# A change to a kernel

A Trainium2 kernel in raw Bass. Each change is traced through the code before it is run; then its result is given, and at the end why.

## The inputs

From the reference program:

~~~python
kernel_name = 'mk_conv_attn_hybrid_d4_conv_nchw128_r4_ca248a'
~~~

The reference program's inputs, by name, type and shape:

~~~text
x: float32 [16, 32, 16, 16]
L0_conv_A: float32 [16, 16]
L0_conv_Bm: float32 [16, 64]
L0_conv_Cm: float32 [64, 16]
L0_conv_D: float32 [64]
L0_conv_W_in: float32 [64, 32]
L0_conv_b_in: float32 [64]
L0_conv_W_out: float32 [32, 64]
L0_conv_b_out: float32 [32]
L0_conv_gamma: float32 [32]
L0_conv_beta: float32 [32]
L1_conv_w1: float32 [16, 32]
L1_conv_b1: float32 [16]
L1_conv_a1: float32 []
L1_conv_w2: float32 [16, 32]
L1_conv_b2: float32 [16]
L1_conv_a2: float32 []
L1_conv_wa: float32 [32, 32]
L1_conv_ba: float32 [32]
L1_conv_aa: float32 []
L2_attn_wq: float32 [32, 32]
L2_attn_wk: float32 [32, 32]
L2_attn_wv: float32 [32, 32]
L2_attn_wo: float32 [32, 32]
L2_attn_lora_A_q: float32 [8, 32]
L2_attn_lora_B_q: float32 [32, 8]
L2_attn_lora_A_k: float32 [8, 32]
L2_attn_lora_B_k: float32 [32, 8]
L2_attn_lora_A_v: float32 [8, 32]
L2_attn_lora_B_v: float32 [32, 8]
L2_ffn_W: float32 [32, 32]
L2_ffn_V: float32 [32, 32]
L2_ffn_gamma: float32 [32]
L2_ffn_beta: float32 [32]
L3_attn_fwd_in_proj: float32 [32, 164]
L3_attn_fwd_conv_w: float32 [96, 4]
L3_attn_fwd_conv_b: float32 [96]
L3_attn_fwd_A_log: float32 [4]
L3_attn_fwd_dt_bias: float32 [4]
L3_attn_fwd_D: float32 [4]
L3_attn_fwd_norm_w: float32 [64]
L3_attn_fwd_out_proj: float32 [64, 32]
L3_attn_bwd_in_proj: float32 [32, 164]
L3_attn_bwd_conv_w: float32 [96, 4]
L3_attn_bwd_conv_b: float32 [96]
L3_attn_bwd_A_log: float32 [4]
L3_attn_bwd_dt_bias: float32 [4]
L3_attn_bwd_D: float32 [4]
L3_attn_bwd_norm_w: float32 [64]
L3_attn_bwd_out_proj: float32 [64, 32]
L3_ffn_ffn_w1: float32 [33, 19, 32, 128]
L3_ffn_ffn_b1: float32 [33, 19, 128]
L3_ffn_ffn_w2: float32 [33, 19, 128, 32]
L3_ffn_ffn_b2: float32 [33, 19, 32]
L3_ffn_wq: float32 [33, 19, 32, 32]
L3_ffn_wk: float32 [33, 19, 32, 32]
L3_ffn_wv: float32 [33, 19, 32, 32]
L3_ffn_wo: float32 [33, 19, 32, 32]
L3_ffn_attn_mask: bool [33, 19]
L3_ffn_ffn_mask: bool [33, 19]
~~~

## The kernel

This version passes the check below. Parts that the changes do not touch are left out, as marked.

~~~python
from contextlib import ExitStack
import numpy as np
import concourse.bass as bass
from concourse import mybir
ALU = mybir.AluOpType
ACT = mybir.ActivationFunctionType
F32 = mybir.dt.float32
BF16 = mybir.dt.bfloat16
U32 = mybir.dt.uint32
I32 = mybir.dt.int32
AX = mybir.AxisListType.X
P = 128
B, C, T = 16, 32, 256
G = P // C
J = B // G
N = J * T
HALF = N // 2
TT = T // P
HEADS = 4
HD = C // HEADS
# ... lines 21 to 25 left out
ARENA = 31232
STATES = B * (T + 1)
BANKS = 8
STEP_BANK = HALF // B
assert BANKS * STEP_BANK == T
UNITS = 3 * B
STEPS = (4, 3, 3)
assert np.prod(STEPS) >= NB
EPS = 1e-5
MASKED = -1e30
ROWS = 2 * G * HEADS
EXP_LN = "natural_log_exp_and_others"
WEIGHTS = [
    ("ident", P), ("centre", P), ("avg_by_group", G), ("block", P), ("eps", 1), ("one", 1),
    ("L0_W_in", P), ("L0_BmT", P), ("L0_AT", P), ("L0_Cm", P), ("L0_W_outT", P),
    ("L0_D", 1), ("L0_b_in", 1), ("L0_W_inT", E2), ("L0_beta", 1), ("L0_gamma", 1), ("L0_b_out", 1),
    ("L1_w1T", P), ("L1_w2T", P), ("L1_waT", P),
    ("L1_b1", 1), ("L1_b2", 1), ("L1_ba", 1), ("L1_a1", 1), ("L1_a2", 1), ("L1_aa", 1),
    ("neg_ident", P), ("ones32", C), ("group_mask", G),
    ("L2_wqT", P), ("L2_wkT", P), ("L2_wvT", P),
    ("L2_A_q", P), ("L2_A_k", P), ("L2_A_v", P), ("L2_B_qT", P), ("L2_B_kT", P), ("L2_B_vT", P),
    ("cos", T), ("sin", T), ("head_mask", G * HEADS), ("L2_wo_by_head", C),
    ("F_WT", P), ("F_VT", P), ("F_gamma", 1), ("F_beta", 1), ("avg_g", P),
    ("M_dtW", 2 * ROWS), ("M_dt_bias", 1), ("M_A_log", 1), ("M_sign", 1),
    ("key_rows", G), ("query_ones", G), ("query_rows", HEADS), ("key_minus_ones", HEADS), ("avg_e", 2 * C),
# ... lines 51 to 65 left out
def hybrid_block(nc, x, weights, consts, w1, w2_biases, wq, wk, wv, wo, attn_mask, ffn_mask, out):
    with ExitStack() as ctx:
        def sb(name, shape, dt=F32):
            return ctx.enter_context(nc.sbuf_tensor(name, shape, dt))
# ... lines 70 to 81 left out
        ps = ctx.enter_context(nc.psum_tensor("ps", [P, 8, HALF], F32))
        wsb = sb("wsb", [P, NW])
        csb = sb("csb", [P, NC], BF16)
        def W(name, rows=P):
            at, w = COL[name]
            return wsb[0:rows, at:at + w]
# ... lines 88 to 95 left out
        X = sb("X", [P, N])
        xc = sb("xc", [P, N])
        sq = sb("sq", [P, N])
        sigma = sb("sigma", [P, J * TT * G])
        xn = sb("xn", [P, N])
# ... lines 101 to 112 left out
        oat = sb("oat", [P, N])
# ... lines 114 to 130 left out
        at = Arena()
# ... lines 132 to 136 left out
        at = Arena()
# ... lines 138 to 146 left out
        at = Arena()
# ... lines 148 to 150 left out
        wout = at(2, 2 * C)
# ... lines 152 to 158 left out
        zf = at(J, 2 * T)
        yg = at(J, 2 * T)
        decay = at(3, HALF)
        gram = at(6, HALF)
# ... lines 163 to 168 left out
        key_side = ((low(xc[:]), low(sq[:])), (low(den[:]), low(vt[:].rearrange("p a b -> p (a b)"))))
# ... lines 170 to 173 left out
        Xj = X[:].rearrange("p (j t) -> p j t", j=J)
        def halves(t):
            return [t[:, h * HALF:(h + 1) * HALF] for h in range(2)]
        def norm_tensor(pe, n):
            for h in range(2):
                pe.wait_ge(s["X ready"], n + 1)
                nc.tensor.matmul(ps[:, h, :], W("centre"), halves(X)[h], start=True, stop=True).then_inc(s["centred"], 1)
            for h in range(2):
                pe.wait_ge(s["squares"], 2 * n + h + 1)
                nc.tensor.matmul(ps[:, 6 + h, :], W("block"), halves(sq)[h], start=True, stop=True).then_inc(s["variance"], 1)
        def norm_vector(dve, n):
            for h in range(2):
                dve.wait_ge(s["1/sigma"], 2 * n + h + 1)
                nc.vector.tensor_tensor(halves(xn)[h], halves(sq)[h], ps[:, h, :], ALU.mult).then_inc(s["normalised"], 1)
        def norm_scalar(act, n):
            if n in (0, 3):
                act.preload_act_table_set(EXP_LN)
            for h in range(2):
                act.wait_ge(s["centred"], 2 * n + h + 1)
                nc.scalar.activation(halves(sq)[h], ps[:, h, :], ACT.Square, scale=C ** -0.5).then_inc(s["squares"], 1)
            for h in range(2):
                act.wait_ge(s["variance"], 2 * n + h + 1)
                nc.scalar.activation(halves(sq)[h], ps[:, 6 + h, :], ACT.Ln, bias=W("eps")).then_inc(s["log variance"], 1)
                act.wait_ge(s["log variance"], 2 * n + h + 1)
                nc.scalar.activation(halves(sq)[h], halves(sq)[h], ACT.Exp, scale=-0.5).then_inc(s["1/sigma"], 1)
        xnj = xn[:].rearrange("p (j t) -> p j t", j=J)
        def fills(n, k, g):
            return G * (BANKS * n + k) + g
        def bank_fill(pe, n, k, g, rows, w_in):
            group = slice(C * g, C * (g + 1))
            if g > 0:
                pe.wait_ge(s["bank filled"], fills(n, k, g))
            nc.tensor.matmul(ps[0:rows, k, g * P:(g + 1) * P], w_in[group, C * g:C * g + rows],
                             xnj[group, :, STEP_BANK * k:STEP_BANK * (k + 1)], start=(g == 0), stop=True, skip_group_check=True)\
                .then_inc(s["bank filled"], 1)
        def bank_out(k, g, rows, w_out):
            mm = nc.tensor.matmul(ps[C * g:C * g + C, k, 0:P], w_out, states[0:rows, g, :, STEP_BANK * k + 1:STEP_BANK * (k + 1) + 1],
                                  start=True, stop=True)
            if g == G - 1:
                mm.then_inc(s["bank out"], 1)
        def step_columns(k, rows, t):
            return ps[0:rows, k, :].rearrange("p (b t) -> p b t", t=STEP_BANK)[:, :, t]
        def recur_tensor(pe, n, rows, w_in, w_state, w_out):
            for t in range(T):
                k, r = t // STEP_BANK, t % STEP_BANK
                if r == 0 and n == 0:
                    pe.wait_ge(s["bank biased"], k + 1)
                if r == 0 and n == 1:
                    pe.wait_ge(s["bank filled"], fills(n, k, G))
# ... lines 223 to 228 left out
                if k < BANKS - 1 and r in (17, 20, 23, 26):
                    if n == 0 and k + 1 == 6 and r == 17:
                        pe.wait_ge(s["L0 skip added"], 2)
# ... lines 232 to 242 left out
        def add_bank_out(dve, n, k):
            dve.wait_ge(s["bank out"], BANKS * n + k + 1)
            cols = Xj[:, :, STEP_BANK * k:STEP_BANK * (k + 1)]
            return nc.vector.tensor_tensor(cols, cols, ps[:, k, 0:P].rearrange("p (j t) -> p j t", j=J), ALU.add)
        def gate(dve, link, d, j):
            dve.wait_ge(s["M products"], 3 * B * d + 12 * (j + 1))
            link(nc.vector.scalar_tensor_tensor(yg[:, j, :], xf[:, j, :], W(("fwd", "bwd")[d] + "_D"), ps[:, 6 + j % 2, :],
                                                ALU.mult, ALU.add))
            dve.wait_ge(s["M z"], 4 * (d + 1))
            nc.vector.tensor_tensor(yg[:, j, :], yg[:, j, :], zf[:, j, :], ALU.mult).then_inc(s["M y"], 1)
        def decay_part(link, d, part):
            rows, dst = cs[ROWS * d:ROWS * (d + 1), :, :], c3[ROWS * part:ROWS * (part + 1), :, :]
            link(nc.vector.tensor_copy(dst, rows))
            if part < 2:
                link(nc.vector.tensor_tensor(rows, rows, dst, ALU.subtract))
        def decay_operand(d, k):
            sums = c3[:, :, 1 - d:1 - d + T]
            if k < G:
                return nc.vector.tensor_scalar(key_side[d][k // 2][:, k % 2, :].rearrange("p (j t) -> p j t", j=J), sums,
                                               W("key_rows")[:, k:k + 1], W("query_ones")[:, k:k + 1], ALU.mult, ALU.add)
            h = k - G
            return nc.vector.tensor_scalar(query_side[d][:, h, :].rearrange("p (j t) -> p j t", j=J), sums,
                                           W("query_rows")[:, h:h + 1], W("key_minus_ones")[:, h:h + 1], ALU.mult, ALU.add)
        at = Arena()
# ... lines 267 to 286 left out
        def routed(name, eng, attention, feed_forward, pick=None):
# ... lines 288 to 290 left out
            op, at, use_a, use_f = (eng.alloc_register(r) for r in ("op", "block", "attention_mask", "ffn_mask"))
# ... lines 292 to 328 left out
        block = ctx.enter_context(nc.Block())
        @block.sync
        def _(sp):
            sp.dma_start(Xj, xr).then_inc(s["x loaded"], 16)
            l0 = COL["L1_w1T"][0]
            sp.dma_start(wsb[:, 0:l0], weights[:, 0:l0]).then_inc(s["L0 weights loaded"], 16)
            sp.dma_start(wsb[:, l0:], weights[:, l0:]).then_inc(s["weights loaded"], 16)
            sp.dma_start(csb[:], consts).then_inc(s["consts loaded"], 16)
            sp.dma_start(masks[:, 0, :], attn_mask.rearrange("(a n) o -> a (n o)", a=1)).then_inc(s["masks loaded"], 16)
            sp.dma_start(masks[:, 1, :], ffn_mask.rearrange("(a n) o -> a (n o)", a=1)).then_inc(s["masks loaded"], 16)
            sp.wait_ge(s["M weights"], 1)
            sp.wait_ge(s["normalised"], 8)
            for i in range(K):
# ... lines 342 to 348 stand in the diff
                                 .to_broadcast([G, C, C])).then_inc(s["R attention weights"], 16)
            def feed_forward(i, op, n, step):
                at = (bass.ds(i, 1), bass.ds(op, 1))
                sp.wait_ge(s["R weights taken"], n + 1)
                sp.dma_start(arriving[:, 0:HID], w1[at[0], at[1], :, :].rearrange("a b c d -> (a b) c d").to_broadcast([G, C, HID]))\
                    .then_inc(s["R weights"], 16)
                sp.dma_start(arriving[:, HID:], w2_biases[at[0], at[1], :, :].rearrange("a b c d -> (a b c) d"))\
                    .then_inc(s["R weights"], 16)
            routed("sync", sp, attention, feed_forward)
            for h in range(2):
                sp.wait_ge(s["X final"], h + 1)
                sp.dma_start(out.rearrange("(j g) c h w -> (g c) j (h w)", g=G)[:, 2 * h:2 * h + 2, :], Xj[:, 2 * h:2 * h + 2, :])\
                    .then_inc(s["stored"], 16)
            sp.wait_ge(s["stored"], 32)
        @block.tensor
        def _(pe):
# ... lines 365 to 368 left out
            pe.wait_ge(s["L0 z bias"], 1)
# ... lines 370 to 372 left out
            norm_tensor(pe, 0)
            pe.wait_ge(s["L0 weights"], 1)
            pe.wait_ge(s["normalised"], 2)
            for g in range(G):
                bank_fill(pe, 0, 0, g, NS, u_w[:])
            for h in range(2):
                nc.tensor.matmul(ps[:, 6 + h, :], g2[:], halves(xn)[h], start=True, stop=True).then_inc(s["L0 skip"], 1)
# ... lines 380 to 384 left out
            pe.wait_ge(s["gn done"], 1)
            for i, w in enumerate(("L1_w2T", "L1_w1T", "L1_waT")):
                for h in range(2):
                    nc.tensor.matmul(ps[:, 2 * i + h, :], W(w), halves(xn)[h], start=True, stop=True).then_inc(s["L1 proj"], 1)
# ... lines 389 to 428 left out
            norm_tensor(pe, 1)
            pe.wait_ge(s["L2 weights"], 1)
            pe.wait_ge(s["normalised"], 4)
            for i, w in enumerate((wqkv[:, 1, :], wrot[:, 1, :], wqkv[:, 0, :], wrot[:, 0, :])):
                for h in range(2):
                    mm = nc.tensor.matmul(ps[:, 2 * i + h, :], w, halves(xn)[h], start=True, stop=True)
                mm.then_inc(s["L2 proj"], 1)
            pe.wait_ge(s["L2 rotated"], 1)
            for jt in range(J * TT):
                mm = nc.tensor.matmul(ps[:, jt // 4, (jt % 4) * P:(jt % 4 + 1) * P], xn[:, jt * P:(jt + 1) * P], wqkv[:, 2, :],
# ... lines 439 to 444 left out
            for u in range(UNITS + 5):
                if u < UNITS:
# ... lines 447 to 452 left out
                    bank = ps[:, part, :]
                    if part == 0:
                        nc.tensor.matmul(bank, CB("identb"), CB("mask_above").unsqueeze(1).to_broadcast([P, HEADS, P]),
                                         start=True, stop=False)
                        for h in range(HEADS):
                            mm = nc.tensor.matmul(bank[:, h * P:(h + 1) * P], q[:, j, 0:P], kz[:, g * HEADS + h, j, 0:P],
                                                  start=False, stop=(h == HEADS - 1))
                    else:
                        for h in range(2):
                            nc.tensor.matmul(bank[:, h * T:(h + 1) * T], q[:, j, P:T],
                                                  kz[:, g * HEADS + 2 * (part - 1) + h, j, :], start=(h == 0), stop=False)
                        mm = nc.tensor.matmul(bank.rearrange("p (h k) -> p h k", h=2)[:, :, P:T], CB("identb"),
# ... lines 465 to 475 left out
                if u >= 5 and (u - 5) % 3 == 0 and (u - 5) // 3 < B:
# ... lines 477 to 479 left out
                    if b >= 2:
                        pe.wait_ge(s["L2 added"], b - 1)
# ... lines 482 to 488 left out
                if u >= 7 and (u - 7) % 3 == 0:
                    b = (u - 7) // 3
                    pe.wait_ge(s["L2 attended"], b + 1)
                    nc.tensor.matmul(ps[C * (b % G):C * (b % G) + C, 6 + b % 2, T:2 * T], W("L2_wo_by_head"),
                                     oat[:, (b % G) * T:(b % G + 1) * T], start=True, stop=True).then_inc(s["L2 out"], 1)
            norm_tensor(pe, 2)
            pe.wait_ge(s["normalised"], 6)
            for h in range(2):
                nc.tensor.matmul(ps[:, 4 + h, :], W("F_WT"), halves(xn)[h], start=True, stop=True).then_inc(s["F proj"], 1)
# ... lines 498 to 503 left out
            norm_tensor(pe, 3)
            pe.wait_ge(s["normalised"], 8)
            for h in range(2):
                mm = nc.tensor.matmul(ps[0:2 * ROWS, 4 + h, :], W("M_dtW"), halves(xn)[h], start=True, stop=True)
            mm.then_inc(s["M dt proj"], 1)
            def project_x(d):
                off = (K - 1) * d
                for gp in range(2):
                    for h in range(2):
                        for gl in range(2):
                            mm = nc.tensor.matmul(ps[E2 * gl:E2 * (gl + 1), 2 * gp + h, :], wx[:, d, :],
                                                  xs[:, 2 * h:2 * h + 2, 2 * gp + gl, off:off + T], start=True, stop=True)
                        mm.then_inc(s["M x proj"], 1)
            def project_z(d):
                for gp in range(2):
                    for h in range(2):
                        nc.tensor.matmul(ps[:, 2 * gp + h, :], W(("fwd", "bwd")[d] + "_z")[:, gp * P:(gp + 1) * P], halves(xn)[h],
                                         start=True, stop=True).then_inc(s["M z proj"], 1)
            def project_out(d):
                pe.wait_ge(s["M squares"], J * (d + 1))
                for bank, lhs, rhs, done in ((4, W("avg_e"), zf, s["M mean squares"]), (6, wout[:, d, :], yg, s["M out"])):
                    for h in range(2):
                        for gp in range(2):
# ... lines 527 to 532 stand in the diff
            pe.wait_ge(s["M z"], 4)
            project_x(0)
            pe.wait_ge(s["M dt"], 1)
            for jt in range(J * TT):
                mm = nc.tensor.matmul(ps[:, 6, jt * 2 * ROWS:(jt + 1) * 2 * ROWS], drow[0:2 * ROWS, 3, jt * P:(jt + 1) * P],
                                      W("ident", 2 * ROWS)[:, 0:2 * ROWS], is_transpose=True, start=True, stop=True)
            mm.then_inc(s["M dt turned"], 1)
            for d in range(2):
                off = (K - 1) * d
                if d == 1:
                    pe.wait_ge(s["M decay"], 3 * B)
                    project_x(1)
                    project_out(0)
                pe.wait_ge(s["M x"], 4 * (d + 1))
                for jt in range(J * TT):
                    for gp in range(2):
                        c0 = gp * T + (jt % TT) * P
                        mm = nc.tensor.matmul(ps[:, jt // 2, (2 * (jt % 2) + gp) * P:(2 * (jt % 2) + gp + 1) * P],
# ... lines 551 to 553 left out
                for i in range(2):
                    if d == 1:
                        pe.wait_ge(s["M mean squares saved"] if i == 0 else s["M out saved"], 2 if i == 0 else 1)
# ... lines 557 to 572 left out
                for n in range(3 * B + 4):
                    if n < 3 * B:
# ... lines 575 to 589 left out
                        if n % 4 == 0:
                            if n < 8:
                                pe.wait_ge(s["M B split"], G * d + (2 if n == 0 else 4))
                            if n >= 8:
                                pe.wait_ge(s["M gram"], 3 * B * d + n - 4)
# ... lines 595 to 601 left out
                    if n >= 5 and n % 2 == 1:
# ... lines 603 to 607 left out
                        last = part == (d if tt_ == 0 else 2)
                        if m % 12 == 0 and 4 * d + j >= 2:
                            pe.wait_ge(s["M y"], 4 * d + j - 1)
                        pe.wait_ge(s["M gram"], 3 * B * d + m + 2)
                        c0 = (b % G // 2) * T + tt_ * P
                        for i in range(2):
                            for one in range(2):
                                g = (b + one) % G
                                for pair in range(2):
                                    h = 2 * pair + i
                                    rows = slice(E2 * one + C * pair, E2 * one + C * (pair + 1))
                                    mm = nc.tensor.matmul(ps[rows, 6 + j % 2, c0:c0 + P], xdt[:, j * TT + st_, g, h, :],
                                                          gram[:, (m + one) % 6, h * P:(h + 1) * P],
# ... lines 621 to 629 stand in the diff
                        mm = nc.tensor.matmul(ps[:, 2 * m + h, :], wbd[:, m, :], halves(xn)[h], start=True, stop=True)
                    mm.then_inc(s["R proj"], 1)
                pe.wait_ge(s["R copied"], n * 3 + 3)
                for jt in range(J * TT):
                    mm = nc.tensor.matmul(ps[:, 6 + jt // 4, (jt % 4) * P:(jt % 4 + 1) * P], oat[:, jt * P:(jt + 1) * P],
                                          W("ident"), is_transpose=True, start=True, stop=True)
                mm.then_inc(s["R values turned"], 1)
# ... lines 637 to 651 left out
                for b in range(B + 1):
# ... lines 653 to 667 left out
                    if b >= 1:
                        j, g = (b - 1) // G, (b - 1) % G
                        pe.wait_ge(s["R exp"], n * B + b)
                        for kt in range(TT):
                            pk = prob[:, (b - 1) % 2, kt * T:(kt + 1) * T]
                            cols = slice((j % 2) * T, (j % 2 + 1) * T)
                            nc.tensor.matmul(ps[C * g:C * g + C, 4 + j // 2, cols], vt[:, j * TT + kt, C * g:C * g + C], pk,
                                             start=(kt == 0), stop=(kt == TT - 1))
                            mm = nc.tensor.matmul(ps[C * g:C * g + C, 6 + j // 2, cols], W("ones32"), pk,
# ... lines 677 to 679 left out
                for h in range(2):
                    mm = nc.tensor.matmul(ps[:, h, :], wbd[:, 3, :], halves(oat)[h], start=True, stop=True)
                mm.then_inc(s["R attention out"], 1)
                pe.wait_ge(s["R attention written"], n + 1)
            def feed_forward(i, op, n, step):
                pe.wait_ge(s["R weights taken"], n + 2)
                nc.tensor.matmul(ps[:, 7, 0:1], w1s[0:C, :], xn[0:C, 0:1], start=True, stop=True).then_inc(s["R first hidden"], 1)
# ... lines 687 to 692 stand in the diff
                        pe.wait_ge(s["op picked"], step + 1)
                    nc.tensor.matmul(ps[:, k, :], w1s[rows, :], halves(xn)[h][rows, :], start=True, stop=True)\
                        .then_inc(s["R hidden"], 1)
                for h in range(2):
                    for name in ("R relu scalar", "R relu vector"):
                        pe.wait_ge(s[name], n * 4 + (2 * h + 2))
                    for g in range(G):
# ... lines 700 to 702 left out
        @block.scalar
        def _(act):
            norm_scalar(act, 0)
# ... lines 706 to 709 left out
            nc.scalar.activation(rstd[:], mv[:, :, 1], ACT.Ln, bias=W("eps")).then_inc(s["gn log"], 1)
            act.wait_ge(s["gn log"], 1)
            nc.scalar.activation(rstd[:], rstd[:], ACT.Exp, scale=-0.5).then_inc(s["gn sigma"], 1)
            for i, bias in enumerate(("L1_b2", "L1_b1", "L1_ba")):
                act.wait_ge(s["L1 proj"], 2 * i + 2)
                nc.scalar.activation(pr[:, i, :], ps[:, 2 * i:2 * i + 2, :].rearrange("p a b -> p (a b)"), ACT.Identity,
                                     bias=W(bias)).then_inc(s["L1 biased"], 1)
            for b in range(B + 2):
                if b < B:
# ... lines 719 to 721 left out
                    for qt in range(TT):
                        ins = nc.scalar.activation(by_query1[:, b % 3, qt * T:(qt + 1) * T], ps[:, b % 3, qt * T:(qt + 1) * T], ACT.Exp,
                                                   bias=softmax1[:, b % 3, 1, qt:qt + 1], accum_out=softmax1[:, b % 3, 2, qt:qt + 1])
# ... lines 725 to 734 left out
            norm_scalar(act, 1)
            act.wait_ge(s["L2 rotated"], 1)
            def keys_scalar(g):
                for h in range(HEADS):
                    gh = g * HEADS + h
                    ins = nc.scalar.activation(kz[:, gh, :, :].rearrange("p j t -> p (j t)"), qk[:, 1, :], ACT.Copy,
                                               scale=W("head_mask")[:, gh:gh + 1])
# ... lines 742 to 745 left out
            for u in range(UNITS + 2):
                if u == 1:
                    keys_scalar(2)
                if u < UNITS:
# ... lines 750 to 753 left out
                    for h in range(heads):
                        ins = nc.scalar.activation(by_query[:, u % 3, h * width:(h + 1) * width],
                                                   ps[:, u % 3, h * width:(h + 1) * width], ACT.Exp,
                                                   bias=softmax[:, u % 3, 1, h:h + 1], scale=HD ** -0.5,
# ... lines 758 to 765 left out
            norm_scalar(act, 2)
            act.wait_ge(s["F variance"], 1)
            nc.scalar.activation(fst[:, 3:4], fst[:, 3:4], ACT.Ln, bias=W("eps")).then_inc(s["F log"], 1)
            act.wait_ge(s["F log"], 1)
            nc.scalar.activation(fst[:, 3:4], fst[:, 3:4], ACT.Exp, scale=-0.5).then_inc(s["F sigma"], 1)
            act.preload_act_table(ACT.Sigmoid)
            recur_scalar(act, 1, C, ACT.Sigmoid)
            norm_scalar(act, 3)
            rows = 2 * ROWS
            act.wait_ge(s["M dt steps"], 1)
            nc.scalar.activation(drow[0:rows, 1, :], drow[0:rows, 1, :], ACT.Exp).then_inc(s["M dt exp"], 1)
            nc.scalar.activation(fst[0:rows, 4:5], W("M_A_log", rows), ACT.Exp).then_inc(s["M dt exp"], 1)
            act.wait_ge(s["M dt exp"], 1)
            nc.scalar.activation(drow[0:rows, 1, :], drow[0:rows, 1, :], ACT.Ln, bias=W("one", rows)).then_inc(s["M dt log"], 1)
            act.preload_act_table(ACT.Silu)
            def gates(d):
                for k in range(4):
                    gp, h = k // 2, k % 2
                    act.wait_ge(s["M z proj"], 4 * d + k + 1)
                    nc.scalar.activation(zf[:, 2 * h:2 * h + 2, gp * T:(gp + 1) * T],
                                         ps[:, k, :].rearrange("p (j t) -> p j t", j=2), ACT.Silu).then_inc(s["M z"], 1)
            def sigmas(d):
                for h in range(2):
                    act.wait_ge(s["M mean squares"], 2 * d + h + 1)
                    nc.scalar.activation(halves(oat)[h], halves(oat)[h] if d == 0 else ps[:, 4 + h, :], ACT.Ln, bias=W("eps"))\
# ... lines 791 to 796 stand in the diff
            gates(0)
            for d in range(2):
                name = ("fwd", "bwd")[d]
                if d == 1:
                    act.wait_ge(s["M y"], J)
                for k in range(4):
                    gp, h = k // 2, k % 2
                    act.wait_ge(s["M x proj"], 4 * d + k + 1)
                    nc.scalar.activation(xf[:, 2 * h:2 * h + 2, gp * T:(gp + 1) * T],
                                         ps[:, k, :].rearrange("p (j t) -> p j t", j=2), ACT.Silu, bias=W(name + "_bx"))\
# ... lines 807 to 810 left out
                if d == 1:
                    for h in range(2):
                        act.wait_ge(s["M mean squares"], h + 1)
                        nc.scalar.activation(halves(oat)[h], ps[:, 4 + h, :], ACT.Copy).then_inc(s["M mean squares saved"], 1)
                act.wait_ge(s["M bc"], 2 * d + 1)
                nc.scalar.activation(bp, banks(4, 6), ACT.Silu, bias=W(name + "_bB")).then_inc(s["M B"], 1)
                act.wait_ge(s["M bc"], 2 * d + 2)
                nc.scalar.activation(cp, banks(6, 8), ACT.Silu, bias=W(name + "_bC")).then_inc(s["M C"], 1)
# ... lines 819 to 821 left out
                for n in range(3 * B):
                    count = 3 * B * d + n
                    act.wait_ge(s["M exponent"], count + 1)
                    if count >= 3:
                        act.wait_ge(s["M gram"], count - 2)
                    nc.scalar.activation(decay[:, n % 3, :], ps[:, n % 4, :], ACT.Exp).then_inc(s["M decay"], 1)
                    if n % 12 == 8 and n > 12:
                        squares(d, n // 12 - 1)
# ... lines 830 to 841 stand in the diff
                    nc.scalar.activation(dst, banks(2 * m, 2 * m + 2), ACT.Copy).then_inc(s["R copied"], 1)
                act.wait_ge(s["R values turned"], n + 1)
                nc.scalar.activation(vt[:].rearrange("p a b -> p (a b)"), banks(6, 8), ACT.Copy).then_inc(s["R values by token"], 1)
                for b in range(B):
                    act.wait_ge(s["R scores T"], n * B + (b + 1))
                    if b >= 2:
                        act.wait_ge(s["R pv"], n * B + (b - 1))
                    nc.scalar.activation(prob[:, b % 2, 0:HALF], ps[:, b % 4, :], ACT.Exp, scale=C ** -0.5).then_inc(s["R exp"], 1)
            def feed_forward(i, op, n, step):
                act.wait_ge(s["R first hidden"], n + 1)
                nc.scalar.activation(token_hidden, ps[:, 7, 0:1], ACT.Relu, bias=b1s).then_inc(s["R first relu"], 1)
                for k in range(0, 2 * G, 2):
                    act.wait_ge(s["R hidden"], n * 8 + (k + 1))
                    nc.scalar.activation(hidden[:, k, :], ps[:, k, :], ACT.Relu, bias=b1s).then_inc(s["R relu scalar"], 1)
            routed("scalar", act, attention, feed_forward)
        @block.vector
        def _(dve):
            link = Chain(dve, s["vector step"])
            dve.wait_ge(s["x loaded"], 16)
            nc.vector.memset(states[:, :, :, 0:1], 0.0).then_inc(s["X ready"], 1)
# ... lines 862 to 864 left out
            nc.vector.tensor_tensor(z_b[:], W("L0_b_in", E2), ps[0:E2, 5, 0:1], ALU.add).then_inc(s["L0 d_wout"], 1)
            dve.wait_ge(s["L0 d_wout"], 2)
            nc.vector.scalar_tensor_tensor(u_w[:], ps[:, 4, 0:P], W("L0_gamma"), W("block"), ALU.mult, ALU.mult)
            nc.vector.tensor_tensor(g1[:], W("block"), ps[:, 4, P:2 * P], ALU.mult).then_inc(s["L0 z bias"], 1)
            dve.wait_ge(s["L0 folds"], 2)
            nc.vector.scalar_tensor_tensor(g2[:], ps[:, 4, 2 * P:3 * P], W("L0_gamma"), W("block"), ALU.mult, ALU.mult)
            nc.vector.tensor_copy(u_b[:], ps[:, 5, 2:3])
            nc.vector.tensor_tensor(o_b[:], W("L0_b_out"), ps[:, 5, 1:2], ALU.add).then_inc(s["L0 weights"], 1)
            norm_vector(dve, 0)
            def bias_bank(k):
                dve.wait_ge(s["bank filled"], fills(0, k, G))
                nc.vector.tensor_scalar(ps[0:NS, k, :], ps[0:NS, k, :], u_b[0:NS], None, ALU.add).then_inc(s["bank biased"], 1)
            bias_bank(0)
            for h in range(2):
                dve.wait_ge(s["L0 skip"], h + 1)
                nc.vector.scalar_tensor_tensor(halves(X)[h], ps[:, 6 + h, :], o_b[:], halves(X)[h], ALU.add, ALU.add)\
                    .then_inc(s["L0 skip added"], 1)
            dve.wait_ge(s["L0 skip added"], 2)
# ... lines 883 to 885 left out
            link(nc.vector.tensor_tensor(idle, tables[0], tables[1], ALU.max))
# ... lines 887 to 891 left out
            link(nc.vector.memset(following[:, NB, :, 0], float(NB)))
            link(nc.vector.tensor_scalar(idle, idle, -1.0, 1.0, ALU.mult, ALU.add))
            for i in reversed(range(NB)):
                link(nc.vector.tensor_tensor(carried[:], following[:, i + 1], idle[:, i, :].unsqueeze(2).to_broadcast([1, NOPS, 3]), ALU.mult))
                link(nc.vector.tensor_tensor(following[:, i], following[:, i], carried[:], ALU.add))
            link(nc.vector.tensor_copy(acting[:], following.rearrange("p n o w -> p (n o w)")))
# ... lines 898 to 902 left out
            link(add_bank_out(dve, 0, BANKS - 1))
            for j in range(J):
                ins = nc.vector.bn_stats(bn6[:, j, :], Xj[:, j, :])
            link(ins)
# ... lines 907 to 910 left out
            link(nc.vector.tensor_copy(lora[:].rearrange("p a b -> p (a b)"), ps[:, 0, 0:3 * P]))
            dve.wait_ge(s["gn sigma"], 1)
            for j in range(J):
                ins = nc.vector.tensor_scalar(xn[:, j * T:(j + 1) * T], Xj[:, j, :], mv[:, j, 0:1], rstd[:, j:j + 1],
                                              ALU.subtract, ALU.mult)
            ins.then_inc(s["gn done"], 1)
            for i, w in enumerate("qkv"):
                link(nc.vector.scalar_tensor_tensor(wqkv[:, i, :], lora[:, i, :], 2.0,
                                                    W("block"), ALU.mult, ALU.mult))
                link(nc.vector.tensor_tensor(wqkv[:, i, :], wqkv[:, i, :], W(f"L2_w{w}T"), ALU.add))
# ... lines 921 to 926 left out
            def prelu(i, slope):
                dve.wait_ge(s["L1 biased"], i + 1)
                link(nc.vector.tensor_scalar(pm[:, i, :], pr[:, i, :], 0.0, W(slope), ALU.min, ALU.mult))
                nc.vector.scalar_tensor_tensor(pm[:, i, :], pr[:, i, :], 0.0, pm[:, i, :], ALU.max, ALU.add)\
# ... lines 931 to 938 left out
            for b in range(B + 1):
                if b < B:
# ... lines 941 to 943 left out
                    link(nc.vector.reduce_max(softmax1[:, b % 3, 0, :], ps[:, b % 3, :].rearrange("p (q k) -> p q k", q=TT), AX))
                    nc.vector.tensor_scalar(softmax1[:, b % 3, 1, :], softmax1[:, b % 3, 0, :], -1.0, None, ALU.mult)\
                        .then_inc(s["L1 minus max"], 1)
                if b >= 1:
                    v = b - 1
                    dve.wait_ge(s["L1 exp"], v + 1)
                    link(nc.vector.reciprocal(softmax1[:, v % 3, 3, :], softmax1[:, v % 3, 2, :]))
# ... lines 951 to 953 left out
            for h in range(2):
                dve.wait_ge(s["L1 pv"], J // 2 * (h + 1))
                ins = nc.vector.tensor_tensor(halves(X)[h], halves(X)[h], ps[:, 6 + h, :], ALU.add)
            ins.then_inc(s["X ready"], 1)
            norm_vector(dve, 1)
            for i in range(2):
                dve.wait_ge(s["L2 proj"], 2 * i + 2)
                angle = [W(t).unsqueeze(1).to_broadcast([P, J, T]) for t in ("cos", "sin")]
                bank = [ps[:, 4 * i + 2 * r:4 * i + 2 * r + 2, :].rearrange("p a (j t) -> p (a j) t", t=T) for r in range(2)]
                dst = qk[:, 1 - i, :]
                nc.vector.tensor_tensor(dst.rearrange("p (j t) -> p j t", j=J), angle[0], bank[0], ALU.mult)
                link(nc.vector.tensor_tensor(qrs.rearrange("p (j t) -> p j t", j=J), angle[1], bank[1], ALU.mult))
                ins = nc.vector.tensor_tensor(dst, dst, qrs, ALU.add)
# ... lines 967 to 974 left out
            for u in range(UNITS + 6):
# ... lines 976 to 979 left out
                if u < UNITS:
# ... lines 981 to 984 left out
                    link(nc.vector.reduce_max(softmax[:, u % 3, 0, 0:heads], ps[:, u % 3, :].rearrange("p (h k) -> p h k", h=heads), AX))
                    nc.vector.tensor_scalar(softmax[:, u % 3, 1, 0:heads], softmax[:, u % 3, 0, 0:heads], -HD ** -0.5, None, ALU.mult)\
                        .then_inc(s["L2 minus max"], 1)
                if u >= 1 and u - 1 < UNITS:
# ... lines 989 to 991 left out
                    link(nc.vector.reciprocal(softmax[:, v % 3, 3, 0:heads], softmax[:, v % 3, 2, 0:heads]))
# ... lines 993 to 995 left out
                if u >= 6 and (u - 6) % 3 == 0 and (u - 6) // 3 < B:
# ... lines 997 to 1000 left out
                    nc.vector.tensor_copy(oat[:, (b % G) * T:(b % G + 1) * T], ps[:, 6 + b % 2, 0:T]).then_inc(s["L2 attended"], 1)
                if u >= 8 and (u - 8) % 3 == 0:
                    b = (u - 8) // 3
                    dve.wait_ge(s["L2 out"], b + 1)
                    rows = X[C * (b % G):C * (b % G) + C, (b // G) * T:(b // G + 1) * T]
                    ins = nc.vector.tensor_tensor(rows, rows, ps[C * (b % G):C * (b % G) + C, 6 + b % 2, T:2 * T], ALU.add)
                    ins.then_inc(s["L2 added"] if b < B - 1 else s["X ready"], 1)
            norm_vector(dve, 2)
# ... lines 1009 to 1011 left out
            link(ins)
            link(nc.vector.bn_aggr(fst[:, 0:2], bn6[:, 0:2, :].rearrange("p a b -> p (a b)")))
            nc.vector.scalar_tensor_tensor(fst[:, 1:2], fst[:, 0:1], fst[:, 0:1], fst[:, 1:2], ALU.mult, ALU.add)\
                .then_inc(s["F row stats"], 1)
            dve.wait_ge(s["F stats"], 1)
            link(nc.vector.tensor_copy(fst[:, 2:4], ps[:, 6, 0:2]))
            link(nc.vector.tensor_tensor(fst[:, 4:5], fst[:, 2:3], fst[:, 2:3], ALU.mult))
            nc.vector.tensor_tensor(fst[:, 3:4], fst[:, 3:4], fst[:, 4:5], ALU.subtract).then_inc(s["F variance"], 1)
            dve.wait_ge(s["F sigma"], 1)
            link(nc.vector.tensor_tensor(fst[:, 5:6], fst[:, 3:4], W("F_gamma"), ALU.mult))
            link(nc.vector.tensor_tensor(fst[:, 6:7], fst[:, 2:3], fst[:, 5:6], ALU.mult))
            link(nc.vector.tensor_tensor(fst[:, 6:7], W("F_beta"), fst[:, 6:7], ALU.subtract))
            for tc in range(TT):
                cols = slice(tc * P, (tc + 1) * P)
                nc.vector.tensor_scalar(xn[:].rearrange("p (j t) -> p j t", j=J)[:, :, cols],
                                        banks(4, 6).rearrange("p (j t) -> p j t", j=J)[:, :, cols], fst[:, 5:6], fst[:, 6:7],
                                        ALU.mult, ALU.add).then_inc(s["F input"], 1)
            nc.vector.memset(wbc.rearrange("p a b c -> p (a b c)"), 0.0)
            nc.vector.memset(xs[:, :, :, 0:K - 1], 0.0)
            link(nc.vector.memset(xs[:, :, :, T:T + K - 1], 0.0))
            nc.vector.memset(xdt.rearrange("p a g h e -> p (a g h e)"), 0.0)
            nc.vector.memset(c3[3 * ROWS:P, :, :], 0.0)
            for d, name in enumerate(("fwd", "bwd")):
# ... lines 1035 to 1037 left out
                ins = nc.vector.tensor_scalar(wout[:, d, :], W(name + "_out"), W(name + "_norm"), None, ALU.mult)
# ... lines 1039 to 1041 left out
            ins.then_inc(s["X ready"], 1)
            norm_vector(dve, 3)
            rows = 2 * ROWS
            dve.wait_ge(s["M dt proj"], 1)
            link(nc.vector.tensor_scalar(drow[0:rows, 0, :], ps[0:rows, 4:6, :].rearrange("p a b -> p (a b)"),
                                         W("M_dt_bias", rows), None, ALU.add))
            nc.vector.scalar_tensor_tensor(drow[0:rows, 1, :], drow[0:rows, 0, :], -1.0, drow[0:rows, 0, :], ALU.mult, ALU.min)\
                .then_inc(s["M dt steps"], 1)
            dve.wait_ge(s["M dt log"], 1)
            nc.vector.scalar_tensor_tensor(drow[0:rows, 3, :], drow[0:rows, 0, :], 0.0, drow[0:rows, 1, :], ALU.max, ALU.add)\
# ... lines 1052 to 1056 left out
            link(nc.vector.tensor_scalar(drow[0:rows, 2, :], drow[0:rows, 3, :], fst[0:rows, 4:5], W("M_sign", rows),
                                         ALU.mult, ALU.mult))
            for j in range(J):
                ins = nc.vector.tensor_tensor_scan(cs[0:rows, j, 1:T + 1], drow[0:rows, 1, 0:T], drow[0:rows, 2, j * T:(j + 1) * T],
                                                   0.0, ALU.mult, ALU.add)
            link(ins)
            for part in range(3):
                decay_part(link, 0, part)
# ... lines 1065 to 1070 stand in the diff
                    nc.vector.tensor_copy(projected, banks(6, 8)).then_inc(s["M out saved"], 1)
                dve.wait_ge(s["M dt by token"], 1)
                def times_dt(q):
                    dve.wait_ge(s["M x turned"], 4 * d + q + 1)
                    for i in range(2):
                        ins = nc.vector.tensor_tensor(
                            xdt[:, 2 * q:2 * q + 2].rearrange("p a g (q i) e -> p a (g q) (i e)", i=2)
                            [:, :, :, i * (C + PH):i * (C + PH) + PH],
# ... lines 1079 to 1091 left out
                for n in range(3 * B):
# ... lines 1093 to 1097 left out
                    nc.vector.tensor_tensor(gram[:, n % 6, :].rearrange("p (h t) -> p h t", h=HEADS),
                                            decay[:, n % 3, :].rearrange("p (h t) -> p h t", h=HEADS),
                                            ps[:, 4 + n // 4 % 2, (n % 4) * P:(n % 4 + 1) * P].unsqueeze(1).to_broadcast([P, HEADS, P]),
                                            ALU.mult).then_inc(s["M gram"], 1)
# ... lines 1102 to 1105 left out
                    if n % 12 == 6 and n > 12:
                        gate(dve, link, d, n // 12 - 1)
                    if d == 0 and n in (6, 9, 12):
                        decay_part(link, 1, n // 3 - 2)
                    if d == 0 and 20 <= n < 20 + G + HEADS:
                        ins = decay_operand(1, n - 20)
                        if n == 20 + G + HEADS - 1:
                            ins.then_inc(s["M decay operands"], 1)
                    if d == 1 and n % 12 == 8:
                        dve.wait_ge(s["M sigma"], 2)
                        cols = slice((n // 12) * T, (n // 12 + 1) * T)
                        link(nc.vector.tensor_tensor(projected[:, cols], projected[:, cols], oat[:, cols], ALU.mult))
# ... lines 1118 to 1132 stand in the diff
                dve.wait_ge(picks, n * 3 + 1)
                dve.sem_inc(s["vector pick step"], 1)
                nc.vector.max(best[:], h0[0:1, 0:NOPS]).then_inc(picks, 1)
                dve.wait_ge(picks, n * 3 + 2)
                dve.sem_inc(s["vector pick step"], 1)
                nc.vector.max_index(op_at[:], best[:], h0[0:1, 0:NOPS]).then_inc(picks, 1)
                dve.wait_ge(picks, n * 3 + 3)
                nc.vector.memset(h0[0:1, 0:1], 0.0).then_inc(s["op picked"], 1)
            def attention(i, op, n):
                dve.wait_ge(s["R attention weights"], n * 64 + 64)
                for m in range(4):
                    ins = nc.vector.tensor_tensor(wbd[:, m, :].rearrange("p (g c) -> p g c", g=G),
                                                  w4[:, m, :].unsqueeze(1).to_broadcast([P, G, C]),
                                                  W("block").rearrange("p (g c) -> p g c", g=G), ALU.mult)
# ... lines 1147 to 1162 left out
                for h in range(2):
                    dve.wait_ge(s["R pv"], n * B + B // 2 * (h + 1))
                    cols = slice(h * HALF, (h + 1) * HALF)
                    nc.vector.reciprocal(den[:, cols], banks(6, 8)[:, cols]).then_inc(s["R reciprocal"], 1)
                    dve.wait_ge(s["R reciprocal"], n * 2 + (h + 1))
                    ins = nc.vector.tensor_tensor(oat[:, cols], den[:, cols], banks(4, 6)[:, cols], ALU.mult)
                ins.then_inc(s["R attended"], 1)
                dve.wait_ge(s["R attention out"], n + 1)
                nc.vector.tensor_copy(xn[:], banks(0, 2)).then_inc(s["R attention written"], 1)
                dve.wait_ge(s["R attention written"], n + 1)
            def feed_forward(i, op, n, step, look):
# ... lines 1174 to 1181 left out
                def relu(k):
                    dve.wait_ge(s["R hidden"], n * 8 + (k + 1))
                    nc.vector.tensor_scalar(hidden[:, k, :], ps[:, k, :], b1s, 0.0, ALU.add, ALU.max)\
                        .then_inc(s["R relu vector"], 1)
                def out_half(h):
                    dve.wait_ge(s["R ffn out"], n * 8 + 4 * (h + 1))
                    nc.vector.tensor_scalar(halves(xn)[h], ps[:, h, :], b2s, None, ALU.add).then_inc(s["R ffn written"], 1)
                relu(1)
                relu(3)
                relu(5)
                relu(7)
                look()
                out_half(0)
# ... lines 1195 to 1201 stand in the diff
def _grouped(w):
    out = np.zeros((P, P), np.float32)
    for g in range(G):
        out[C * g:C * g + w.shape[0], C * g:C * g + w.shape[1]] = w
    return out
def _slots(v):
    out = np.zeros(v.shape[:-1] + (G, C), np.float32)
    out[..., :, :v.shape[-1]] = v[..., None, :]
    return out.reshape(v.shape[:-1] + (P,))
def _pack(a):
    w = np.zeros((P, NW), np.float32)
    def put(name, v):
        at, width = COL[name]
# ... lines 1215 to 1222 left out
    put("block", _grouped(np.ones((C, C))))
    put("centre", _grouped(np.eye(C) - 1.0 / C))
    put("avg_by_group", np.repeat(np.eye(G), C, axis=0) / C)
    put("avg_g", np.tile(np.eye(C), (G, G)) / G)
    put("eps", np.full(P, EPS))
# ... lines 1228 to 1291 left out
    use, group, head = (v.reshape(-1) for v in np.meshgrid(range(2), range(G), range(HEADS), indexing="ij"))
# ... lines 1293 to 1296 left out
    put("avg_e", np.repeat(np.repeat(np.eye(2), E2, axis=0), C, axis=1) / E2)
# ... lines 1298 to 1301 left out
        at, width = CCOL[name]
# ... lines 1303 to 1331 left out
~~~

## The check

Each version is built for the chip and then run in the instruction-level simulator with its race detector on. The run must end, and the outputs must be finite and agree with the reference within bounds. A version can fail by a data race, a semaphore race, a deadlock, NaN or inf, wrong values, a read of memory that it has not written, or a refusal by the build. The simulator fills memory that was never written with NaN and refuses most reads of bytes that still belong to an earlier tile.

## Change 1, to the kernel above

~~~diff
--- before.py
+++ after.py
@@ -342,7 +342,7 @@
                 for g in range(G):
                     sp.dma_start(xs[C * i:C * i + C, :, g, K - 1 - i:K - 1 - i + T],
                                  xn[C * g:C * g + C, :].rearrange("p (j t) -> p j t", j=J)).then_inc(s["M stack"], 16)
-            sp.wait_ge(s["normalised"], 10)
+            sp.wait_ge(s["normalised"], 9)
             def attention(i, op, n):
                 for m, w in enumerate((wq, wk, wv, wo)):
                     sp.dma_start(w4[:, m, :], w[bass.ds(i, 1), bass.ds(op, 1), :, :].rearrange("a b c d -> (a b) c d")
@@ -527,6 +527,14 @@
                             mm = nc.tensor.matmul(ps[2 * C * gp:2 * C * (gp + 1), bank + h, :], lhs,
                                                   rhs[:, 2 * h:2 * h + 2, gp * T:(gp + 1) * T], start=True, stop=True)
                         mm.then_inc(done, 1)
+            def project_last(j):
+                pe.wait_ge(s["M squares"], J + j + 1)
+                bank = (4, 5, 2, 3)[j]
+                for at, lhs, rhs, done in ((0, W("avg_e"), zf, s["M mean squares last"]), (T, wout[:, 1, :], yg, s["M out last"])):
+                    for gp in range(2):
+                        mm = nc.tensor.matmul(ps[2 * C * gp:2 * C * (gp + 1), bank, at:at + T], lhs,
+                                              rhs[:, j, gp * T:(gp + 1) * T], start=True, stop=True)
+                    mm.then_inc(done, 1)
             project_z(0)
             pe.wait_ge(s["M weights"], 1)
             pe.wait_ge(s["M stack"], 16 * K * G)
@@ -621,9 +629,18 @@
                                                           start=(first and i == 0), stop=(last and i == 1))
                                 if i == 1:
                                     mm.then_inc(s["M products"], 1)
-            project_out(1)
-            norm_tensor(pe, 4)
+                    if d == 1 and n == 3 * B + 2:
+                        project_last(0)
+            pe.wait_ge(s["M gram"], 6 * B)
+            for j in range(1, J):
+                project_last(j)
+            for h in range(2):
+                pe.wait_ge(s["X halves"], h + 1)
+                nc.tensor.matmul(ps[:, h, :], W("centre"), halves(X)[h], start=True, stop=True).then_inc(s["centred"], 1)
+                pe.wait_ge(s["squares"], 8 + h + 1)
+                nc.tensor.matmul(ps[:, 6 + h, :], W("block"), halves(sq)[h], start=True, stop=True).then_inc(s["variance"], 1)
             def attention(i, op, n):
+                pe.wait_ge(s["normalised"], 10)
                 pe.wait_ge(s["R attention weights spread"], n + 1)
                 for m in range(3):
                     for h in range(2):
@@ -687,6 +704,7 @@
                 pe.wait_ge(s["R first relu"], n + 1)
                 nc.tensor.matmul(ps[0:1, 7, P:P + C], token_hidden, w2s, start=True, stop=False)
                 nc.tensor.matmul(ps[0:1, 7, P:P + C], b2s, W("ident")[:, 0:C], start=False, stop=True).then_inc(s["R first out"], 1)
+                pe.wait_ge(s["normalised"], 10)
                 for k in range(2 * G):
                     h, rows = k // G, slice(C * (k % G), C * (k % G) + C)
                     if k == 2 * G - 1:
@@ -791,6 +809,12 @@
                         .then_inc(s["M log"], 1)
                     act.wait_ge(s["M log"], 2 * d + h + 1)
                     nc.scalar.activation(halves(oat)[h], halves(oat)[h], ACT.Exp, scale=-0.5).then_inc(s["M sigma"], 1)
+            def sigma_last(j):
+                cols = oat[:, j * T:(j + 1) * T]
+                act.wait_ge(s["M mean squares last"], j + 1)
+                nc.scalar.activation(cols, ps[:, (4, 5, 2, 3)[j], 0:T], ACT.Ln, bias=W("eps")).then_inc(s["M log last"], 1)
+                act.wait_ge(s["M log last"], j + 1)
+                nc.scalar.activation(cols, cols, ACT.Exp, scale=-0.5).then_inc(s["M sigma last"], 1)
             def squares(d, j):
                 act.wait_ge(s["M y"], J * d + j + 1)
                 nc.scalar.activation(zf[:, j, :], yg[:, j, :], ACT.Square).then_inc(s["M squares"], 1)
@@ -830,12 +854,21 @@
                     if d == 1 and n == 2:
                         act.wait_ge(s["M mean squares saved"], 2)
                         sigmas(0)
+                if d == 1:
+                    act.wait_ge(s["M forward added"], 1)
+                    sigma_last(0)
                 squares(d, J - 1)
                 if d == 0:
                     act.preload_act_table(ACT.Silu)
-            act.wait_ge(s["M forward added"], 1)
-            sigmas(1)
-            norm_scalar(act, 4)
+            for j in range(1, J):
+                sigma_last(j)
+            for h in range(2):
+                act.wait_ge(s["centred"], 8 + h + 1)
+                nc.scalar.activation(halves(sq)[h], ps[:, h, :], ACT.Square, scale=C ** -0.5).then_inc(s["squares"], 1)
+                act.wait_ge(s["variance"], 8 + h + 1)
+                nc.scalar.activation(halves(sq)[h], ps[:, 6 + h, :], ACT.Ln, bias=W("eps")).then_inc(s["log variance"], 1)
+                act.wait_ge(s["log variance"], 8 + h + 1)
+                nc.scalar.activation(halves(sq)[h], halves(sq)[h], ACT.Exp, scale=-0.5).then_inc(s["1/sigma"], 1)
             def attention(i, op, n):
                 for m, dst in enumerate((rq[:, 0, :], rq[:, 1, :], oat[:])):
                     act.wait_ge(s["R proj"], n * 3 + (m + 1))
@@ -1065,6 +1098,14 @@
             for k in range(G + HEADS):
                 ins = decay_operand(0, k)
             ins.then_inc(s["M decay operands"], 1)
+            def add_last(j):
+                cols = slice(j * T, (j + 1) * T)
+                dve.wait_ge(s["M sigma last"], j + 1)
+                dve.wait_ge(s["M out last"], j + 1)
+                link(nc.vector.tensor_tensor(oat[:, cols], oat[:, cols], ps[:, (4, 5, 2, 3)[j], T:2 * T], ALU.mult))
+                ins = nc.vector.tensor_tensor(X[:, cols], X[:, cols], oat[:, cols], ALU.add)
+                if j % 2 == 1:
+                    ins.then_inc(s["X halves"], 1)
             for d, name in enumerate(("fwd", "bwd")):
                 if d == 1:
                     dve.wait_ge(s["M out"], 2)
@@ -1118,15 +1159,14 @@
                         ins = nc.vector.tensor_tensor(X[:, cols], X[:, cols], projected[:, cols], ALU.add)
                         if n == 44:
                             ins.then_inc(s["M forward added"], 1)
+                if d == 1:
+                    add_last(0)
                 gate(dve, link, d, J - 1)
-            for h in range(2):
-                dve.wait_ge(s["M sigma"], 2 + h + 1)
-                dve.wait_ge(s["M out"], 2 + h + 1)
-                link(nc.vector.tensor_tensor(halves(oat)[h], halves(oat)[h], ps[:, 6 + h, :], ALU.mult))
-                ins = nc.vector.tensor_tensor(halves(X)[h], halves(X)[h], halves(oat)[h], ALU.add)
-            ins.then_inc(s["X ready"], 1)
-            norm_vector(dve, 4)
-            dve.wait_ge(s["normalised"], 10)
+            for j in range(1, J):
+                add_last(j)
+            def normalise(h):
+                dve.wait_ge(s["1/sigma"], 8 + h + 1)
+                nc.vector.tensor_tensor(halves(xn)[h], halves(sq)[h], ps[:, h, :], ALU.mult).then_inc(s["normalised"], 1)
             picks = s["first of tokens"]
             def pick(n):
                 nc.vector.transpose(h0[:], xn[0:C, 0:C]).then_inc(picks, 1)
@@ -1195,7 +1235,11 @@
                 out_half(1)
                 dve.wait_ge(s["R ffn written"], n * 2 + 2)
             dve.sem_inc(s["R weights taken"], 1)
+            normalise(0)
+            dve.wait_ge(s["normalised"], 9)
             pick(0)
+            normalise(1)
+            dve.wait_ge(s["normalised"], 10)
             routed("vector", dve, attention, feed_forward, pick)
             for h in range(2):
                 nc.vector.tensor_tensor(halves(X)[h], halves(X)[h], halves(xn)[h], ALU.add).then_inc(s["X final"], 1)
~~~

### Trace

1. Hunks in order.
 - sync: `normalised` wait 10→9.
 - tensor: new `project_last(j)` on banks 4,5,2,3. Mean squares go to columns 0:T and output to T:2T. New semaphores are `M mean squares last` and `M out last`.
 - tensor loop: `project_last(0)` at d=1, n=50, then a wait `M gram` ≥ 96, then j=1..3. The norm is rewritten per half, on `X halves`.
 - tensor attention and feed_forward: added `normalised` ≥ 10.
 - scalar: `sigma_last(j)` (`M log last`, `M sigma last`, `oat`), with `sigma_last(0)` before `squares(1,3)`. The norm is interleaved by half.
 - vector: `add_last(j)`, j=0 before the last gate. `normalise(h)` is split around `pick(0)`.

2. Does bank 4 still hold live gram inputs at n=50? The vector reads `ps[:, 4 + n // 4 % 2, ...]`: bank 4 for n=40..43, bank 5 for n=44..47. At PE n=49 the pair is m=44, whose wait is `M gram` ≥ 48+44+2 = 94, so grams through 45 are finished. Bank 4 is free. Banks 5, 2 and 3 are used after `pe.wait_ge(s["M gram"], 6 * B)` = 96. The last gram reads decay 47, which ACT produced from bank 3, so the exponent banks are drained as far as the printed lines show.

3. Could the new wait chain hang? ACT reaches `sigma_last(0)` before `squares(1,3)`. It needs `M forward added` (vector n=44) and `M mean squares last` ≥ 1 (PE n=50). PE there needs `M squares` ≥ 5, given by `squares(1,0)` at ACT n=20. The vector then runs `add_last(0)` and `gate(...,3)`. The gate needs products 96, produced at PE n=51, which waits on gram only. `squares(1,3)` follows that gate and gives 8 to `project_last(3)`. No cycle appears.

4. Products for m=44..47 go to bank 7 (j=3), and `project_last(0)` starts groups in bank 4. `start=True` clears bits only over its own bank and the quadrants written, so the sums in bank 7 survive. Within bank 4 the second `start=True` at T:2T clears bits of 0:T but not data, and nothing accumulates onto that data later.

5. Who touches one of these banks while PE still writes it? For j=0 the PE order is:
 - two matmuls to `ps[0:64, 4, 0:T]` and `ps[64:128, 4, 0:T]`, the second with `mm.then_inc(done, 1)` on `M mean squares last`;
 - then, with no wait, two matmuls to the same rows of `ps[..., 4, T:2T]`, the second incrementing `M out last`.

 ACT does `act.wait_ge(s["M mean squares last"], j + 1)` and then reads `ps[:, 4, 0:T]` with Ln. It does not wait on `M out last`. The ACT read and the PE output writes are therefore unordered, in one bank and all four quadrants.

6. Are the disjoint columns a defence? The Trainium skill's PSUM page says two engines on the same bank and quadrant at once raise `PSUM_COLLISION`, even at disjoint columns, and that protection must be by bank × quadrant. The removed `project_out(1)` kept mean squares in banks 4+h and output in 6+h, with one increment per finished bank. The new packing loses that separation.

7. Does timing keep them apart anyway? At j=0, ACT has finished its decays before gram 94/96 can complete, and `M forward added` came at vector n=44. ACT is then likely parked on `M mean squares last`. Ln starts as that semaphore rises, just as PE begins 2 fp32 matmuls of 256 columns into bank 4. Overlap is the normal schedule here. For j=1 and 2 PE runs ahead while ACT is held behind `squares(1,3)`, so those usually miss each other. For j=3 the order is again open.

8. Vector against ACT in that bank: `add_last` waits for both `M sigma last` and `M out last`. Sigma follows Ln through `M log last`, so the vector's read at T:2T comes after ACT's read and PE's writes. This pair is ordered.

9. `oat` reuse: `sigma_last(0)` overwrites columns 0:T. The vector's last reads of old `oat` are at n=8, 20, 32, 44, and `M forward added` is raised on the X add that follows the last. That wait closes it. X columns of `add_last(3)` against the add at n=44: ACT's passage through `M forward added` precedes `M sigma last`.

10. Half norm: `X halves` rises after j=1 and j=3, matching halves 0 and 1. `centred`, `squares`, `variance` and `log variance` use 9 and 10, consistent with four prior norms. Variance in banks 6 and 7 comes after both gates, because `add_last(1)` follows `gate(...,3)`.

11. Early pick: `pick(0)` reads `xn[0:C, 0:C]`, covered by `normalised` 9. Can `R first hidden` write bank 7 while ACT reads variance half 1 there? It first waits `R weights taken` ≥ 2. The printed increment before `normalise(0)` gives 1. The next is in the vector's feed_forward, whose lines are left out, but that function runs after `dve.wait_ge(s["normalised"], 10)`. Thus it closes if the second increment is there.

12. sync at 9: half 0 normalised implies every `add_last` is done. Of the norm, only half 1's work on `X`, `sq`, `xn` and PSUM remains. The arena offsets of `w4` and `arriving` are left out. The creation of the new semaphore names is also left out.

13. Weighing: the control flow, counts and buffer reuse hold on the printed lines. The one open pair is ACT's Ln read of bank 4 against PE's output matmuls into bank 4, repeated for banks 5, 2 and 3. It is met first at j=0. A checker that treats PSUM by bank should report it as a data race. One that compares only bytes would let the version through, so some chance of passing remains.

Verdict before the run: it fails with a data race (chance of passing: 33 in 100).

### Result

The version failed with a data race.

~~~text
PsumBankConflict: PSUM bank conflict (core 0): Activation READ(ps) and the earlier PE WRITE(ps) both use PSUM bank 4, partitions 0-31, and nothing orders them: the earlier instruction is PE instruction #2177 and engine Activation is only synchronized with PE instructions through #2176.
Prior Instruction I-3457 :  PE Matmult out=[dt.float32@ps_set+2304:[[4096, 64], [1, 256]]] in=[dt.float32@arena_set+19376:[[31232, 128], [1, 256]], dt.float32@arena_set+4464:[[31232, 128], [1, 64]]] start_tensor_calc=True stop_tensor_calc=True tile_size=(128, 64) tile_position=(0, 0) 
Current Instruction I-5951 : ACT Activation wait:S[s_M_mean_squares_last]>=1 out=[dt.float32@oat_set:[[1024, 128], [1, 256]]] in=[dt.float32@ps_set+2048:[[4096, 128], [1, 256]], dt.float32@wsb_set+388:[[4932, 128], [1, 1]], 1, 0] func=ActivationFunctionType.Ln  update:S[s_M_log_last]++1
~~~

## Trying a fix

Step 5 found this. PE #2177 is the first output matmul (offset 2304, bank 4, column T); Ln I-5951 reads offset 2048, ordered only through #2176. `sigma_last(j)` must also wait for the bank's last writer, `M out last`; that one wait covers banks 4, 5, 2 and 3.

~~~diff
--- before.py
+++ after.py
@@ -813,4 +813,5 @@
                 cols = oat[:, j * T:(j + 1) * T]
                 act.wait_ge(s["M mean squares last"], j + 1)
+                act.wait_ge(s["M out last"], j + 1)
                 nc.scalar.activation(cols, ps[:, (4, 5, 2, 3)[j], 0:T], ACT.Ln, bias=W("eps")).then_inc(s["M log last"], 1)
                 act.wait_ge(s["M log last"], j + 1)
~~~

`M out last` rises after all four matmuls of `project_last(j)`, so each Ln follows every write to its bank. PE raises it without waiting on ACT after the mean squares, so no cycle or count changes. The vector's read already follows both. The remaining risk is a second fault that the first one hid, chiefly in the early pick, the `normalised` wait of 9 on sync, or left-out arena lines. Chance of passing: 85 in 100.

The patched version passed the check.

The run confirms that the Ln ordered behind `M out last` passes the check; the patched version was not run on a chip. The patch cures the fault. It gives up the overlap of the Ln with the output matmuls of the same j, and it makes the wait on `M mean squares last` redundant. Raising `M mean squares last` after the output matmuls in `project_last` would supply the same order. The early pick and the split norm were not tested alone.

## Why change 1 failed

The rule comes from the Trainium skill's PSUM page: two engines must be ordered per bank and quadrant, even at disjoint columns. Before the change `project_out(1)` raised each mean-square increment after the last write to its bank, and its output went to other banks.

A chip would be harmed when the accesses overlap: the skill gives status 1004 and mostly wrong data for the colliding reader. How often this kernel would overlap is not run.

The trace in hindsight. The forecast was right. Step 5 decided it by naming the increment that precedes two more writes into bank 4; step 6 supplied the bank × quadrant rule. Step 7 is false in "ACT has finished its decays before gram 94/96 can complete": `M gram` 94 is 48+46, so it covers only n=0..45, and decays 46 and 47 may still be ahead of the Ln. Its claim that overlap is normal was thus a guess, though no order follows either way. Step 2's "the pair is m=44" rests on left-out lines. Steps 11 and 12 leave left-out lines open; the patched version passed with them as they stand. The failing result settles the doubt in step 13 whether the check compares banks or bytes: columns 0:256 and 256:512 conflicted.

To carry over. When a change packs two matmul results into one PSUM bank and signals the first before the second is written, check that the first reader, where it is another engine on a quadrant that the later result is written to, is ordered against the later write: either the reader waits for that write or the write waits for the reader. Disjoint columns do not separate the engines.
